# A change to a kernel

A Trainium2 kernel in Tile for eight cores. Each change is traced through the code before it is run; then its result is given, and at the end why.

## The inputs

From the reference program:

~~~python
kernel_name = 'mk_conv_attn_hybrid_d2_conv_nchw2048_r4_cdaf0f'
~~~

The reference program's inputs, by name, type and shape, before any split over the cores:

~~~text
x: bfloat16 [8, 512, 16, 16]
L0_conv_cfc_w: bfloat16 [512, 3]
L0_conv_bn_w: bfloat16 [512]
L0_conv_bn_b: bfloat16 [512]
L1_attn_w_q: bfloat16 [512, 512]
L1_attn_w_k: bfloat16 [512, 512]
L1_attn_w_v: bfloat16 [512, 512]
L1_attn_w_o: bfloat16 [512, 512]
L1_ffn_gate_w: bfloat16 [8, 512]
L1_ffn_wg: bfloat16 [8, 512, 256]
L1_ffn_wu: bfloat16 [8, 512, 256]
L1_ffn_wd: bfloat16 [8, 256, 512]
L1_ffn_sg: bfloat16 [512, 512]
L1_ffn_su: bfloat16 [512, 512]
L1_ffn_sd: bfloat16 [512, 512]
~~~

## The kernel

This version passes the check below.

~~~python
import numpy as np
import concourse.bass as bass
from concourse import mybir
F32 = mybir.dt.float32
BF16 = mybir.dt.bfloat16
ALU = mybir.AluOpType
ACT = mybir.ActivationFunctionType
AX = mybir.AxisListType
NT = 33
GRID = np.round(0.5 * np.sinh(np.linspace(-1, 1, NT + 1) * np.arcsinh(130.0)) * 64) / 64
SC = float(1.0 / np.sqrt(32.0) / 30.0)
BIG = 1e12
def input_shard_spec():
    return {"x": (("core_a", "core_b", "hbm"), None, None, None)}
def _const_table():
    w = np.diff(GRID)
    first = lambda a: np.concatenate([a[:1], np.diff(a), [0.0]])
    dT = np.concatenate([GRID[:1], np.diff(GRID)])
    dT[-1] = 0.0
    rows = np.concatenate([GRID, dT, first(NT / w)[: NT + 1], first(w / NT**3)[: NT + 1], np.arange(NT + 1)])
    rows = np.repeat(rows.reshape(1, -1), 128, 0)
    ph = np.repeat(np.array([[0.5, 0.5, 0.5, 0.5, -0.5]]), 128, 0)
    return np.concatenate([rows, ph], 1).astype(np.float32)
def kernel(tc, ins, outs):
    nc = tc.nc
    out = outs[0]
    tab = _const_table()
    NC_ = tab.shape[1]
    V, G, A, PE = nc.vector, nc.gpsimd, nc.scalar, nc.tensor
    with (
        tc.sbuf_pool(name="sb", bufs=1) as sb,
        tc.sbuf_pool(name="moe", bufs=4) as mp,
        tc.psum_pool(name="ps", bufs=1) as ps,
        tc.manual_schedule(
            engines={
                mybir.EngineType.PE,
                mybir.EngineType.Activation,
                mybir.EngineType.DVE,
                mybir.EngineType.Pool,
            }
        ),
    ):
        _cnt = [0]
        def T(shape, dt, name):
            return sb.tile(shape, dt, name=name)
        def PP(tag="a", bufs=4, dt=F32):
            _cnt[0] += 1
            n = 512 if dt == F32 else 1024
            return ps.tile([128, n], dt, name=f"p{tag}{_cnt[0]}", tag=tag, bufs=bufs)
        def GU(dt=F32):
            return PP("gu", 3, dt)
        xt = T([128, 4, 256], BF16, "xt")
        nc.sync.dma_start(out=xt[:], in_=ins["x"].rearrange("b (p k) h w -> p (b k) (h w)", k=4))
        ct = T([128, NC_], F32, "ct")
        nc.sync.dma_start(out=ct[:], in_=nc.inline_tensor(tab, name="ctab")[:, :])
        wnat = {}
        wna = [sb.tile([128, 2, 2048], BF16, name=f"wna{i}", tag=f"wn{i}") for i in range(2)]
        for n in ("q", "k", "v"):
            wnat[n] = wna["qkv".index(n) // 2][:, "qkv".index(n) % 2, :].rearrange("p (g i) -> p g i", g=4)
            nc.sync.dma_start(out=wnat[n], in_=ins["L1_attn_w_" + n].rearrange("(g p) i -> p g i", p=128))
        cw3 = T([128, 4, 3], BF16, "cw3")
        nc.sync.dma_start(out=cw3[:], in_=ins["L0_conv_cfc_w"].rearrange("(p k) j -> p k j", k=4))
        bnw = T([128, 4], BF16, "bnw")
        bnb = T([128, 4], BF16, "bnb")
        nc.sync.dma_start(out=bnw[:], in_=ins["L0_conv_bn_w"].rearrange("(p k) -> p k", k=4))
        nc.sync.dma_start(out=bnb[:], in_=ins["L0_conv_bn_b"].rearrange("(p k) -> p k", k=4))
        wnat["o"] = wna[1][:, 1, :].rearrange("p (g i) -> p g i", g=4)
        nc.sync.dma_start(out=wnat["o"], in_=ins["L1_attn_w_o"].rearrange("(p k) i -> p k i", k=4))
        gwn = T([8, 512], BF16, "gwn")
        nc.sync.dma_start(out=gwn[:], in_=ins["L1_ffn_gate_w"][:, :])
        sgu = {}
        for n in ("sg", "su"):
            sgu[n] = T([128, 4, 512], BF16, n)
            nc.sync.dma_start(out=sgu[n][:], in_=ins["L1_ffn_" + n].rearrange("(p k) i -> p k i", k=4))
        sd = T([128, 4, 512], BF16, "sd")
        nc.sync.dma_start(out=sd[:], in_=ins["L1_ffn_sd"].rearrange("(t p) h -> p t h", p=128))
        wg, wu, wd = [], [], []
        for e in range(8):
            wg.append(T([128, 4, 256], BF16, f"wg{e}"))
            wu.append(T([128, 4, 256], BF16, f"wu{e}"))
            wd.append(T([128, 2, 512], BF16, f"wd{e}"))
            nc.sync.dma_start(out=wg[e][:], in_=ins["L1_ffn_wg"][e].rearrange("(p k) i -> p k i", k=4))
            nc.sync.dma_start(out=wu[e][:], in_=ins["L1_ffn_wu"][e].rearrange("(p k) i -> p k i", k=4))
            nc.sync.dma_start(out=wd[e][:], in_=ins["L1_ffn_wd"][e].rearrange("(t p) h -> p t h", p=128))
        thr0, dT, dI, dW, iota = [ct[:, i * (NT + 1) : (i + 1) * (NT + 1)] for i in range(5)]
        pexp = ct[:, 5 * (NT + 1) : 5 * (NT + 1) + 5]
        mhalf = pexp[:, 4:5]
        warm = T([128, 1], F32, "warm")
        G.memset(warm[:], 0.0)
        A.activation(warm[:], warm[:], ACT.Tanh)
        onesb = T([128, 128], BF16, "onesb")
        G.memset(onesb[:], 1.0)
        identf = T([128, 128], F32, "identf")
        G.memset(identf[:], 1.0)
        G.affine_select(identf[:], identf[:], [[-1, 128]], ALU.is_equal, 0.0, base=0, channel_multiplier=1)
        ident = identf[:]
        bdt = T([128, 32, 4], F32, "bdt")
        G.memset(bdt[:], 1.0 / 4096.0)
        G.affine_select(bdt[:], bdt[:], [[-4, 32], [0, 4]], ALU.is_ge, 0.0, base=0, channel_multiplier=1)
        G.affine_select(bdt[:], bdt[:], [[4, 32], [0, 4]], ALU.is_ge, 0.0, base=3, channel_multiplier=-1)
        bd = bdt[:].rearrange("p a b -> p (a b)")
        identb = T([128, 128], BF16, "identb")
        G.tensor_copy(identb[:], ident)
        onesm = T([128, 128], BF16, "onesm")
        G.memset(onesm[:], 1.0 / 512.0)
        maskb = T([128, 128], BF16, "maskb")
        G.memset(maskb[:], 0.0)
        G.affine_select(maskb[:], maskb[:], [[-1, 128]], ALU.is_ge, -1e30, base=0, channel_multiplier=1)
        vaug = [T([128, 16, 33], BF16, f"va{i}") for i in range(2)]
        for i in range(2):
            G.memset(vaug[i][:, :, 32:33], 1.0)
        def dummy(n):
            d = PP("y", 1)
            for _ in range(n):
                PE.matmul(d[:, 0:128], lhsT=onesb[:], rhs=onesb[:], start=True, stop=True, skip_group_check=True)
        st = T([128, 2, 4], F32, "st")
        U01 = T([128, 2, 4], F32, "U01")
        U = T([128, 3, 4], F32, "U")
        junk = T([128, 256], BF16, "junk")
        for k in range(4):
            A.activation(junk[:], xt[:, k, :], ACT.Square, accum_out=st[:, 1, k : k + 1])
        V.tensor_reduce(out=st[:, 0, :], in_=xt[:], axis=AX.X, op=ALU.add)
        V.tensor_reduce(out=U01[:, 1, :], in_=xt[:], axis=AX.X, op=ALU.max)
        gst = PP()
        PE.matmul(gst[:, 0:8], lhsT=bd, rhs=st[:].rearrange("p a k -> p (a k)"), start=True, stop=True)
        pw = T([128, 5], F32, "pw")
        cv = T([128, 4], F32, "cv")
        V.scalar_tensor_tensor(cv[:], st[:, 0, :], -1.0 / 256.0, st[:, 0, :], ALU.mult, ALU.mult)
        V.tensor_scalar(U01[:, 0, :], st[:, 0, :], 1.0 / 256.0, None, ALU.mult)
        V.tensor_tensor(cv[:], st[:, 1, :], cv[:], ALU.add)
        gs = T([128, 2], F32, "gs")
        V.tensor_reduce(out=gs[:], in_=gst[:, 0:8].rearrange("p (a k) -> p a k", a=2), axis=AX.X, op=ALU.add)
        gm = gs[:, 0:1]
        ngm = T([128, 1], F32, "ngm")
        V.tensor_reduce(out=ngm[:], in_=gst[:, 0:4], axis=AX.X, op=ALU.add, negate=True)
        V.tensor_scalar(pw[:, 0:4], cv[:], 1.0 / 255.0, 0.0, ALU.mult, ALU.max)
        gv = T([128, 1], F32, "gv")
        V.scalar_tensor_tensor(gv[:], ngm[:], gm, gs[:, 1:2], ALU.mult, ALU.add)
        V.tensor_scalar(pw[:, 4:5], gv[:], 0.0, 1e-5, ALU.max, ALU.add)
        pr = T([128, 5], F32, "pr")
        G.tensor_tensor(pr[:], pw[:], pexp, ALU.pow)
        cstd = pr[:, 0:4]
        rstd = pr[:, 4:5]
        V.tensor_scalar(U[:, 0:2, :], U01[:], gm, rstd, ALU.subtract, ALU.mult)
        V.tensor_scalar(U[:, 2, :], cstd, rstd, None, ALU.mult)
        hr = T([128, 2], F32, "hr")
        G.tensor_scalar(hr[:, 0:1], rstd, 0.5, 0.0, ALU.mult, ALU.add)
        G.tensor_scalar(hr[:, 1:2], rstd, 0.5, 1.0, ALU.mult, ALU.add)
        cwb3 = T([128, 3, 4], F32, "cwb3")
        bns = T([128, 4], F32, "bns")
        G.tensor_scalar(bns[:], bnw[:], float(1.0 / np.sqrt(1.0 + 1e-5)), 0.0, ALU.mult, ALU.add)
        G.tensor_tensor(
            cwb3[:], cw3[:].rearrange("p k j -> p j k"), bns[:].unsqueeze(1).to_broadcast([128, 3, 4]), ALU.mult
        )
        gz = T([128, 4, 4], F32, "gz")
        G.tensor_copy(gz[:, 3, :], bnb[:])
        wT = {n: T([128, 4, 512], BF16, "wT" + n) for n in "qkv"}
        woT = T([128, 4, 512], BF16, "woT")
        wos = T([128, 4], F32, "wos")
        womb = T([128, 4], BF16, "womb")
        gateT = T([128, 4, 8], BF16, "gateT")
        def tr_qkv(n, kk):
            pt = GU(BF16)
            for k2 in range(2):
                for g in range(4):
                    PE.transpose(
                        pt[:, k2 * 512 + g * 128 : k2 * 512 + (g + 1) * 128],
                        wnat[n][:, g, kk * 2 + k2 :: 4],
                        identb[:],
                    )
            A.copy(wT[n][:, 2 * kk : 2 * kk + 2, :], pt[:])
        def tr_o(gg):
            pt = GU(BF16)
            for g2 in range(2):
                g = gg * 2 + g2
                for k in range(4):
                    PE.transpose(
                        pt[:, g2 * 512 + k * 128 : g2 * 512 + (k + 1) * 128],
                        wnat["o"][:, k, g * 128 : (g + 1) * 128],
                        identb[:],
                    )
                A.activation(
                    woT[:, g, :], pt[:, g2 * 512 : (g2 + 1) * 512], ACT.Identity, bias=wos[:, g : g + 1]
                )
        def tr_gate():
            pt = GU(BF16)
            for k in range(4):
                PE.transpose(pt[:, k * 8 : (k + 1) * 8], gwn[:, k::4], identb[0:8, 0:8])
            A.copy(gateT[:], pt[:, 0:32])
        def wo_mean():
            wp = PP()
            for g in range(4):
                for k in range(4):
                    PE.matmul(
                        wp[:, g : g + 1],
                        lhsT=wnat["o"][:, k, g * 128 : (g + 1) * 128],
                        rhs=onesm[:, 0:1],
                        start=k == 0,
                        stop=k == 3,
                    )
            A.activation(wos[:], wp[:, 0:4], ACT.Copy, scale=-1.0)
            A.copy(womb[:], wp[:, 0:4])
        tr_qkv("q", 0)
        tr_qkv("q", 1)
        tr_qkv("k", 0)
        fill = [
            [lambda: tr_qkv("k", 1)],
            [lambda: tr_qkv("v", 0)],
            [wo_mean, lambda: tr_qkv("v", 1)],
            [lambda: tr_o(0)],
        ]
        nd = [6, 8, 8, 2]
        Uf = U[:].rearrange("p j k -> p (j k)")
        v = Uf
        m = None
        for r in range(4):
            n0, n = (0, NT + 1) if r in (0, 3) else (1, NT)
            thr = (thr0 if r == 0 else iota)[:, n0 : n0 + n]
            cmpt = T([128, 12, n], BF16, f"cmpt{r}")
            V.tensor_tensor(
                cmpt[:],
                v.unsqueeze(2).to_broadcast([128, 12, n]),
                thr.unsqueeze(1).to_broadcast([128, 12, n]),
                ALU.is_le,
            )
            cnt = PP()
            for c in range(12):
                PE.matmul(cnt[:, 0:n], lhsT=onesb[:], rhs=cmpt[:, c, :], start=c == 0, stop=c == 11)
            for f in fill[r]:
                f()
            dummy(nd[r])
            mj = T([128, NT + 1], F32, f"mj{r}")
            vn = T([128, 12], F32, f"v{r}")
            if r == 0:
                ls = T([128, 3], F32, "ls")
                for i, tb in enumerate((dT, dI, dW)):
                    V.scalar_tensor_tensor(
                        mj[:], cnt[:, 0:n], 767.5, tb, ALU.is_lt, ALU.mult, accum_out=ls[:, i : i + 1]
                    )
                    if i == 1:
                        V.tensor_scalar(vn[:], v, ls[:, 0:1], ls[:, 1:2], ALU.subtract, ALU.mult)
                w3 = T([128, 1], F32, "w3")
                G.tensor_tensor(w3[:], ls[:, 2:3], ls[:, 2:3], ALU.mult)
                G.tensor_tensor(w3[:], w3[:], ls[:, 2:3], ALU.mult)
                cws = T([128, 3, 4], F32, "cws")
                G.tensor_scalar(cws[:], cwb3[:], w3[:], 0.0, ALU.mult, ALU.add)
                v = vn[:]
            else:
                m = T([128, 1], F32, f"m{r}")
                V.tensor_scalar(mj[:, 0:n], cnt[:, 0:n], 767.5, 0.0, ALU.is_lt, ALU.add, accum_out=m[:])
                if r < 3:
                    V.tensor_scalar(vn[:], v, m[:], float(NT), ALU.subtract, ALU.mult)
                    v = vn[:]
        ab = T([128, 2, 12], F32, "ab")
        V.tensor_scalar(ab[:, 0, :], v, m[:], -BIG, ALU.is_gt, ALU.mult)
        V.tensor_scalar(ab[:, 1, :], v, m[:], -BIG, ALU.is_le, ALU.mult)
        V.tensor_tensor(ab[:, 0, :], ab[:, 0, :], v, ALU.add)
        V.tensor_tensor(ab[:, 1, :], ab[:, 1, :], v, ALU.subtract)
        abm = T([128, 2], F32, "abm")
        V.tensor_reduce(out=abm[:], in_=ab[:], axis=AX.X, op=ALU.max)
        abp = PP()
        for i in range(2):
            PE.matmul(
                abp[:, i * 128 : (i + 1) * 128],
                lhsT=abm[:, i : i + 1].to_broadcast([128, 128]),
                rhs=ident,
                start=True,
                stop=True,
            )
        tr_o(1)
        tr_gate()
        dummy(24)
        sel = T([128, 1], F32, "sel")
        mk = T([128, NT + 1], F32, "mk")
        V.tensor_scalar(mk[:], cnt[:, 0 : NT + 1], 768.0, 0.0, ALU.is_equal, ALU.add, accum_out=sel[:])
        V.tensor_scalar(sel[:], sel[:], 1.0, -0.5, ALU.min, ALU.mult)
        AB = T([128, 2], F32, "AB")
        V.tensor_reduce(out=AB[:], in_=abp[:, 0:256].rearrange("p (a t) -> p a t", a=2), axis=AX.X, op=ALU.max)
        dab = T([128, 1], F32, "dab")
        V.tensor_scalar(dab[:], AB[:, 0:1], AB[:, 1:2], sel[:], ALU.add, ALU.mult)
        d1 = T([128, 3, 4], F32, "d1")
        V.tensor_scalar(d1[:], v.rearrange("p (j k) -> p j k", j=3), AB[:, 0:1], dab[:], ALU.subtract, ALU.subtract)
        d2 = T([128, 3, 4], F32, "d2")
        de = T([128, 3, 4], F32, "de")
        V.tensor_tensor(de[:], d1[:], cws[:], ALU.mult)
        V.tensor_tensor(d2[:], d1[:], d1[:], ALU.mult)
        V.tensor_tensor(gz[:, 0:3, :], d2[:], de[:], ALU.mult)
        z = T([128, 4], F32, "z")
        V.tensor_reduce(out=z[:], in_=gz[:].rearrange("p j k -> p k j"), axis=AX.X, op=ALU.add)
        th = T([128, 4], F32, "th")
        A.activation(th[:], z[:], ACT.Tanh, scale=0.5)
        avb = T([128, 2, 4], F32, "avb")
        av, bv = avb[:, 0, :], avb[:, 1, :]
        V.tensor_scalar(av, th[:], hr[:, 0:1], hr[:, 1:2], ALU.mult, ALU.add)
        V.tensor_scalar(bv, av, 1.0, ngm[:], ALU.subtract, ALU.mult)
        avh = T([128, 2, 4], BF16, "avh")
        V.tensor_scalar(avh[:], avb[:], 1.0 / 512.0, None, ALU.mult)
        t1f = [T([128, 4, 128], F32, f"t1f{i}") for i in range(2)]
        c1f = [T([128, 4, 128], F32, f"c1f{i}") for i in range(2)]
        msb = [T([128, 128], F32, f"msb{i}") for i in range(2)]
        cb1 = [[T([128, 2, 128], BF16, f"c1b{i}{h}") for h in range(2)] for i in range(2)]
        Ms = {}
        def t1_part(i, k, eng):
            sl = slice(i * 128, (i + 1) * 128)
            if eng == "V":
                V.tensor_scalar(
                    t1f[i][:, k, :], xt[:, k, sl], avb[:, 0, k : k + 1], avb[:, 1, k : k + 1], ALU.mult, ALU.add
                )
            else:
                A.activation(
                    t1f[i][:, k, :], xt[:, k, sl], ACT.Identity, scale=avb[:, 0, k : k + 1], bias=avb[:, 1, k : k + 1]
                )
        def mean1(i, tag, bufs):
            sl = slice(i * 128, (i + 1) * 128)
            M = PP(tag, bufs)
            Ms[i] = M
            for k in range(4):
                PE.matmul(
                    M[:, 0:128],
                    lhsT=avh[:, 0, k : k + 1].to_broadcast([128, 128]),
                    rhs=xt[:, k, sl],
                    start=k == 0,
                    stop=False,
                )
            for k in range(4):
                PE.matmul(
                    M[:, 0:128],
                    lhsT=avh[:, 1, k : k + 1].to_broadcast([128, 128]),
                    rhs=onesb[:],
                    start=False,
                    stop=k == 3,
                )
        def center1(i, h):
            V.tensor_tensor(
                cb1[i][h][:],
                t1f[i][:, 2 * h : 2 * h + 2, :],
                Ms[i][:, 0:128].unsqueeze(1).to_broadcast([128, 2, 128]),
                ALU.subtract,
            )
        def c1res(i):
            G.tensor_tensor(c1f[i][:], t1f[i][:], msb[i][:].unsqueeze(1).to_broadcast([128, 4, 128]), ALU.subtract)
        def dm(t, n):
            for _ in range(n):
                PE.matmul(t[:, 384:512], lhsT=onesb[:], rhs=onesb[:], start=True, stop=True, skip_group_check=True)
        sq1 = [T([128, 4, 128], BF16, f"sq1{i}") for i in range(2)]
        sq2 = [T([128, 4, 128], BF16, f"sq2{i}") for i in range(2)]
        rcs, rps, vps = {}, {}, {}
        def var_mm(key, sq, tag="a", bufs=4):
            vp = PP(tag, bufs)
            vps[key] = vp
            for k in range(4):
                PE.matmul(vp[:, 0:1], lhsT=sq[:, k, :], rhs=onesm[:, 0:1], start=k == 0, stop=k == 3)
        def var_pow(key):
            ve = T([128, 1], F32, f"ve{key}")
            V.tensor_scalar(ve[:], vps[key][:, 0:1], 1e-5, None, ALU.add)
            rc = T([128, 1], F32, f"rc{key}")
            G.tensor_tensor(rc[:], ve[:], mhalf, ALU.pow)
            rcs[key] = rc
        def row_mm(key, tag="a", bufs=4):
            rp = PP(tag, bufs)
            PE.matmul(rp[:, 0:128], lhsT=rcs[key][:].to_broadcast([128, 128]), rhs=ident, start=True, stop=True)
            rps[key] = rp
        qT = [T([128, 4, 128], BF16, f"qT{i}") for i in range(2)]
        kT = [T([128, 4, 128], BF16, f"kT{i}") for i in range(2)]
        rr = [T([128, 128], F32, f"rr{i}") for i in range(2)]
        pj = {}
        def proj(i, n, tag="a", bufs=4):
            pp = PP(tag, bufs)
            pj[n, i] = pp
            c = lambda k: cb1[i][k // 2][:, k % 2, :]
            if n == "v":
                for k in range(4):
                    PE.matmul(pp[:], lhsT=c(k), rhs=wT["v"][:, k, :], start=k == 0, stop=k == 3)
                return
            for k in range(4):
                for g in range(4):
                    PE.matmul(
                        pp[:, g * 128 : (g + 1) * 128],
                        lhsT=wT[n][:, k, g * 128 : (g + 1) * 128],
                        rhs=c(k),
                        start=k == 0 and g == 0,
                        stop=k == 3,
                        skip_group_check=True,
                    )
        def evac(i, n):
            if n == "v":
                A.activation(
                    vaug[i][:, :, 0:32], pj[n, i][:].rearrange("p (h d) -> p h d", h=16), ACT.Copy, scale=rcs[1, i][:]
                )
            else:
                V.tensor_tensor(
                    (qT if n == "q" else kT)[i][:],
                    pj[n, i][:].rearrange("p (g t) -> p g t", g=4),
                    rr[i][:].unsqueeze(1).to_broadcast([128, 4, 128]),
                    ALU.mult,
                )
        mx = [T([128, i + 1, 16], F32, f"mx{i}") for i in range(2)]
        tt = [sb.tile([128, i + 1, 16, 128], F32, name=f"tt{i}") for i in range(2)]
        tm = [T([128, 16], BF16, f"tm{i}") for i in range(2)]
        P = [T([128, i + 1, 16, 128], BF16, f"P{i}") for i in range(2)]
        bk = {}
        def st_mask(i, jj, tag="a", bufs=4):
            bk["st", i, i, jj] = PP(tag, bufs)
            PE.matmul(
                bk["st", i, i, jj][:],
                lhsT=identb[:],
                rhs=maskb[:].unsqueeze(1).to_broadcast([128, 4, 128]),
                start=True,
                stop=False,
                skip_group_check=True,
            )
        def st_mm(i, j, jjs, tag="a", bufs=4):
            for jj in jjs:
                if ("st", i, j, jj) not in bk:
                    bk["st", i, j, jj] = PP(tag, bufs)
            for g in range(4):
                for jj in jjs:
                    PE.matmul(
                        bk["st", i, j, jj][:, g * 128 : (g + 1) * 128],
                        lhsT=qT[i][32 * jj : 32 * jj + 32, g, :],
                        rhs=kT[j][32 * jj : 32 * jj + 32, g, :],
                        start=j != i,
                        stop=True,
                        skip_group_check=True,
                    )
        def st_max(i, j, jj):
            V.tensor_reduce(
                out=mx[i][:, j, 4 * jj : 4 * jj + 4],
                in_=bk["st", i, j, jj][:].rearrange("p (g t) -> p g t", g=4),
                axis=AX.X,
                op=ALU.max,
            )
        def ts_mm(i, j, jjs, tags):
            for jj, (tag, bufs) in zip(jjs, tags):
                bk["ts", i, j, jj] = PP(tag, bufs)
            for g in range(4):
                for jj in jjs:
                    PE.matmul(
                        bk["ts", i, j, jj][:, g * 128 : (g + 1) * 128],
                        lhsT=kT[j][32 * jj : 32 * jj + 32, g, :],
                        rhs=qT[i][32 * jj : 32 * jj + 32, g, :],
                        start=True,
                        stop=True,
                        skip_group_check=True,
                    )
        def ts_tanh(i, j, jj):
            A.activation(
                tt[i][:, j, 4 * jj : 4 * jj + 4, :],
                bk["ts", i, j, jj][:].rearrange("p (g t) -> p g t", g=4),
                ACT.Tanh,
                scale=SC,
            )
        def tmax(i, jjs):
            sl = slice(4 * jjs[0], 4 * jjs[-1] + 4)
            if i == 1:
                V.tensor_tensor(mx[1][:, 0, sl], mx[1][:, 0, sl], mx[1][:, 1, sl], ALU.max)
            A.activation(tm[i][:, sl], mx[i][:, 0, sl], ACT.Tanh, scale=SC)
        def bc_mm(i, jj):
            bc = PP()
            bk["bc", i, jj] = bc
            for g in range(4):
                PE.matmul(
                    bc[:, g * 128 : (g + 1) * 128],
                    lhsT=tm[i][:, 4 * jj + g : 4 * jj + g + 1].to_broadcast([128, 128]),
                    rhs=identb[:],
                    start=True,
                    stop=True,
                )
        def sub(i, jj):
            sl = tt[i][:, :, 4 * jj : 4 * jj + 4, :]
            V.tensor_tensor(
                sl,
                sl,
                bk["bc", i, jj][:].rearrange("p (g t) -> p g t", g=4).unsqueeze(1).to_broadcast([128, i + 1, 4, 128]),
                ALU.subtract,
            )
        def expo(i, jj):
            A.activation(
                P[i][:, :, 4 * jj : 4 * jj + 4, :], tt[i][:, :, 4 * jj : 4 * jj + 4, :], ACT.Exp, scale=30.0
            )
            dl = P[i][:, i, 4 * jj : 4 * jj + 4, :]
            G.affine_select(dl, dl, [[0, 4], [1, 128]], ALU.is_ge, 0.0, base=0, channel_multiplier=-1)
        an = [T([128, 4, 4, 32], BF16, f"an{i}") for i in range(2)]
        aT = [T([128, 4, 128], BF16, f"aT{i}") for i in range(2)]
        rs = [T([128, 16], F32, f"rs{i}") for i in range(2)]
        c2f = [T([128, 4, 128], F32, f"c2f{i}") for i in range(2)]
        tl = [T([128, 4, 128], BF16, f"tl{i}") for i in range(2)]
        def pv(i, b):
            O = PP()
            bk["O", i, b] = O
            O3 = O[:, 0:264].rearrange("p (h d) -> p h d", h=8)
            for h8 in range(8):
                hp = b * 8 + h8
                h = 4 * (hp % 4) + hp // 4
                for j in range(i + 1):
                    PE.matmul(O3[:, h8, :], lhsT=P[i][:, j, hp, :], rhs=vaug[j][:, h, :], start=j == 0, stop=j == i)
        def norm(i, b):
            O = bk["O", i, b]
            V.reciprocal(rs[i][:, 8 * b : 8 * b + 8], O[:, 0:264].rearrange("p (h d) -> p h d", h=8)[:, :, 32])
            V.tensor_tensor(
                an[i][:].rearrange("p g jj d -> p jj g d")[:, 2 * b : 2 * b + 2, :, :],
                O[:, 0:264].rearrange("p (jj g d) -> p jj g d", jj=2, g=4)[:, :, :, 0:32],
                rs[i][:, 8 * b : 8 * b + 8]
                .rearrange("p (jj g) -> p jj g", jj=2)
                .unsqueeze(3)
                .to_broadcast([128, 2, 4, 32]),
                ALU.mult,
            )
        def tra(i):
            pt = PP(dt=BF16)
            for g in range(4):
                PE.transpose(pt[:, g * 128 : (g + 1) * 128], an[i][:, g, :, :].rearrange("p jj d -> p (jj d)"), identb[:])
            A.copy(aT[i][:], pt[:, 0:512])
        def wo_mm(i):
            W = PP()
            bk["W", i] = W
            for k in range(4):
                for g in range(4):
                    PE.matmul(
                        W[:, k * 128 : (k + 1) * 128],
                        lhsT=woT[:, g, k * 128 : (k + 1) * 128],
                        rhs=aT[i][:, g, :],
                        start=g == 0,
                        stop=g == 3,
                    )
        def wr_mm(i):
            wr = PP()
            bk["wr", i] = wr
            for g in range(4):
                PE.matmul(
                    wr[:, 0:128],
                    lhsT=womb[:, g : g + 1].to_broadcast([128, 128]),
                    rhs=aT[i][:, g, :],
                    start=g == 0,
                    stop=g == 3,
                )
        def center2(i, h):
            sl = slice(2 * h, 2 * h + 2)
            V.tensor_tensor(
                c2f[i][:, sl, :],
                bk["W", i][:, h * 256 : (h + 1) * 256].rearrange("p (k t) -> p k t", k=2),
                c1f[i][:, sl, :],
                ALU.add,
            )
            A.activation(sq2[i][:, sl, :], c2f[i][:, sl, :], ACT.Square)
        def scale2(i, h):
            sl = slice(2 * h, 2 * h + 2)
            V.tensor_tensor(
                tl[i][:, sl, :],
                c2f[i][:, sl, :],
                rps[2, i][:, 0:128].unsqueeze(1).to_broadcast([128, 2, 128]),
                ALU.mult,
            )
        c2b = [T([128, 4, 128], BF16, f"c2b{i}") for i in range(2)]
        c2l = [T([128, 4, 128], BF16, f"c2l{i}") for i in range(2)]
        cw = [T([128, 8], BF16, f"cw{i}") for i in range(2)]
        cwb = [T([128, 8, 128], BF16, f"cwb{i}") for i in range(2)]
        x2 = [T([128, 4, 128], F32, f"x2{i}") for i in range(2)]
        mr = [T([128, 128], F32, f"mr{i}") for i in range(2)]
        def split2(i):
            A.copy(c2b[i][:], c2f[i][:])
            G.tensor_tensor(c2l[i][:], c2f[i][:], c2b[i][:], ALU.subtract)
        def logits_mm(i):
            lgp = PP()
            bk["lg", i] = lgp
            for n, t in enumerate((c2b[i], c2l[i])):
                for k in range(4):
                    PE.matmul(
                        lgp[:, 0:8], lhsT=t[:, k, :], rhs=gateT[:, k, :], start=n + k == 0, stop=n == 1 and k == 3
                    )
        rt = {}
        def route_a(i):
            l = T([128, 8], F32, f"lg{i}")
            V.tensor_scalar(l[:], bk["lg", i][:, 0:8], rcs[2, i][:], None, ALU.mult)
            m8 = T([128, 8], F32, f"m8{i}")
            V.max(out=m8[:], in_=l[:])
            nm = T([128, 1], F32, f"nm{i}")
            V.tensor_scalar(nm[:], m8[:, 0:1], -1.0, None, ALU.mult)
            ex = T([128, 8], F32, f"ex{i}")
            A.activation(ex[:], l[:], ACT.Exp, bias=nm[:])
            rt[i] = (l, m8, ex)
        def route_b(i):
            l, m8, ex = rt[i]
            em = T([128, 8], F32, f"em{i}")
            es = T([128, 1], F32, f"es{i}")
            V.scalar_tensor_tensor(em[:], l[:], m8[:, 1:2], ex[:], ALU.is_ge, ALU.mult, accum_out=es[:])
            er = T([128, 1], F32, f"er{i}")
            V.reciprocal(er[:], es[:])
            V.tensor_scalar(cw[i][:], em[:], er[:], 0.5, ALU.mult, ALU.mult)
        def cwb_mm(i, h):
            cp = PP()
            for e in range(4):
                PE.matmul(
                    cp[:, e * 128 : (e + 1) * 128],
                    lhsT=cw[i][:, 4 * h + e : 4 * h + e + 1].to_broadcast([128, 128]),
                    rhs=identb[:],
                    start=True,
                    stop=True,
                )
            A.copy(cwb[i][:, 4 * h : 4 * h + 4, :], cp[:])
        def resid2(i):
            V.tensor_tensor(mr[i][:], bk["wr", i][:, 0:128], msb[i][:], ALU.add)
            G.tensor_tensor(x2[i][:], c2f[i][:], mr[i][:].unsqueeze(1).to_broadcast([128, 4, 128]), ALU.add)
        mine0 = T([128, 4, 128], BF16, "mine0")
        mine1 = [T([128, 128], BF16, f"mine1{k}") for k in range(4)]
        every0 = sb.tile([128, 8, 512], BF16, name="every0", tag="wn0")
        every1t = sb.tile([128, 4, 8, 128], BF16, name="every1", tag="wn1")
        every1 = [every1t[:, k, :, :] for k in range(4)]
        GW = [
            (
                lambda k, it, s=s: sgu["sg"][:, k, (2 * s + it) * 128 : (2 * s + it + 1) * 128],
                lambda k, it, s=s: sgu["su"][:, k, (2 * s + it) * 128 : (2 * s + it + 1) * 128],
                lambda it, k, s=s: sd[:, 2 * s + it, k::4],
                None,
            )
            for s in range(2)
        ] + [
            (
                lambda k, it, e=e: wg[e][:, k, it * 128 : (it + 1) * 128],
                lambda k, it, e=e: wu[e][:, k, it * 128 : (it + 1) * 128],
                lambda it, k, e=e: wd[e][:, it, k::4],
                e,
            )
            for e in range(8)
        ]
        gus, hs = {}, {}
        def up(i, e):
            gw, uw, _, _ = GW[e]
            gu = GU()
            gus[i, e] = gu
            for half, w in enumerate((gw, uw)):
                for it in range(2):
                    for k in range(4):
                        PE.matmul(
                            gu[:, (half * 2 + it) * 128 : (half * 2 + it + 1) * 128],
                            lhsT=w(k, it),
                            rhs=tl[i][:, k, :],
                            start=k == 0,
                            stop=k == 3,
                        )
        aas = {}
        def act_a(i, e):
            gu = gus[i, e]
            th_ = mp.tile([128, 256], BF16, name="th_", bufs=3)
            A.activation(th_[:], gu[:, 0:256], ACT.Tanh, scale=0.5)
            a_ = mp.tile([128, 256], BF16, name="a_", bufs=3)
            V.scalar_tensor_tensor(a_[:], th_[:], 1.0, gu[:, 0:256], ALU.add, ALU.mult)
            aas[i, e] = a_
        def act_b(i, e):
            gu = gus[i, e]
            a_ = aas[i, e]
            ce = GW[e][3]
            h_ = mp.tile([128, 2, 128], BF16, name="h_", bufs=11)
            if ce is None:
                V.scalar_tensor_tensor(h_[:], a_[:], 0.5, gu[:, 256:512], ALU.mult, ALU.mult)
            else:
                b_ = mp.tile([128, 2, 128], BF16, name="b_", bufs=3)
                if i == 0 and 2 <= e <= 5:
                    u_ = mp.tile([128, 256], BF16, name="u_", bufs=2)
                    A.copy(u_[:], gu[:, 256:512])
                    G.tensor_tensor(b_[:], a_[:], u_[:], ALU.mult)
                else:
                    V.tensor_tensor(b_[:], a_[:], gu[:, 256:512], ALU.mult)
                G.tensor_tensor(h_[:], b_[:], cwb[i][:, ce, :].unsqueeze(1).to_broadcast([128, 2, 128]), ALU.mult)
            hs[i, e] = h_
        def send0():
            with tc.collective(replica_groups=[list(range(8))], shared_outs=[every0[:]], sems=1) as cc:
                (recv,) = cc.sems
                cc.remote_dma_broadcast_einops(
                    every0[:], mine0[:].rearrange("p k t -> p (k t)"), remote_sem=recv, repeat="R p f -> S p R f"
                )
                cc.wait_inc(recv, 16, acquire=[every0[:]])
            ov = out.rearrange("r (p k) h w -> p r k (h w)", k=4)
            for k in range(4):
                nc.sync.dma_start(out=ov[:, :, k, 0:128], in_=every0[:, :, k * 128 : (k + 1) * 128])
        E_ = mybir.EngineType
        Y4 = [("y", 1), ("gu", 3), ("gu", 3), ("gu", 3)]
        t1_part(0, 0, "V")
        t1_part(0, 1, "A")
        t1_part(0, 2, "V")
        t1_part(0, 3, "A")
        mean1(0, "y", 1)
        center1(0, 0)
        center1(0, 1)
        for h in range(2):
            A.activation(sq1[0][:, 2 * h : 2 * h + 2, :], cb1[0][h][:], ACT.Square)
        A.copy(msb[0][:], Ms[0][:, 0:128])
        proj(0, "q")
        var_mm((1, 0), sq1[0])
        mean1(1, "y", 1)
        proj(0, "k")
        for k in range(4):
            t1_part(1, k, "V" if k < 2 else "A")
        var_pow((1, 0))
        center1(1, 0)
        center1(1, 1)
        row_mm((1, 0))
        A.copy(rr[0][:], rps[1, 0][:, 0:128])
        A.copy(msb[1][:], Ms[1][:, 0:128])
        proj(0, "v", "gu", 3)
        evac(0, "q")
        evac(0, "k")
        for jj in range(4):
            st_mask(0, jj)
        evac(0, "v")
        c1res(0)
        st_mm(0, 0, range(4))
        ts_mm(0, 0, range(4), [("gu", 3)] * 3 + [("y", 1)])
        for jj in range(4):
            st_max(0, 0, jj)
            ts_tanh(0, 0, jj)
            tmax(0, [jj])
        for h in range(2):
            A.activation(sq1[1][:, 2 * h : 2 * h + 2, :], cb1[1][h][:], ACT.Square)
        proj(1, "q", "gu", 3)
        bc_mm(0, 0)
        bc_mm(0, 1)
        bc_mm(0, 2)
        sub(0, 0)
        expo(0, 0)
        sub(0, 1)
        var_mm((1, 1), sq1[1], "gu", 3)
        bc_mm(0, 3)
        expo(0, 1)
        proj(1, "k", "gu", 3)
        sub(0, 2)
        var_pow((1, 1))
        expo(0, 2)
        sub(0, 3)
        expo(0, 3)
        row_mm((1, 1), "y", 1)
        pv(0, 0)
        dm(bk["O", 0, 0], 4)
        A.copy(rr[1][:], rps[1, 1][:, 0:128])
        norm(0, 0)
        evac(1, "q")
        pv(0, 1)
        norm(0, 1)
        proj(1, "v", "gu", 3)
        tra(0)
        evac(1, "k")
        evac(1, "v")
        dm(bk["O", 0, 1], 6)
        wo_mm(0)
        ts_mm(1, 0, range(4), Y4)
        ts_tanh(1, 0, 0)
        st_mm(1, 0, [0, 1])
        center2(0, 0)
        center2(0, 1)
        ts_tanh(1, 0, 1)
        st_max(1, 0, 0)
        var_mm((2, 0), sq2[0])
        dm(vps[2, 0], 8)
        var_pow((2, 0))
        st_max(1, 0, 1)
        ts_tanh(1, 0, 2)
        ts_tanh(1, 0, 3)
        split2(0)
        row_mm((2, 0))
        wr_mm(0)
        ts_mm(1, 1, range(4), Y4)
        scale2(0, 0)
        scale2(0, 1)
        for jj in range(4):
            ts_tanh(1, 1, jj)
        st_mm(1, 0, [2, 3])
        st_max(1, 0, 2)
        st_max(1, 0, 3)
        c1res(1)
        Y = PP("y", 1)
        def down0(e):
            for it in range(2):
                for k in range(4):
                    PE.matmul(
                        Y[:, k * 128 : (k + 1) * 128],
                        lhsT=GW[e][2](it, k),
                        rhs=hs[0, e][:, it, :],
                        start=e == 0 and it == 0 and k == 0,
                        stop=False,
                        skip_group_check=True,
                    )
        def stp(jj):
            st_mask(1, jj[0])
            st_mask(1, jj[1])
            st_mm(1, 1, jj)
            st_max(1, 1, jj[0])
            st_max(1, 1, jj[1])
        L = lambda f, *a: (lambda: f(*a))
        mid = {
            0: [L(stp, [0, 1])],
            1: [L(stp, [2, 3])],
            2: [L(tmax, 1, [0, 1, 2, 3]), L(bc_mm, 1, 0), L(sub, 1, 0)],
            3: [L(bc_mm, 1, 1), L(sub, 1, 1)],
            4: [L(bc_mm, 1, 2), L(sub, 1, 2)],
            5: [L(bc_mm, 1, 3), L(sub, 1, 3)],
            7: [L(norm, 1, 0)],
            8: [L(norm, 1, 1)],
        }
        end = {
            0: [L(logits_mm, 0), L(route_a, 0)],
            1: [L(route_b, 0)],
            2: [L(cwb_mm, 0, 0), L(cwb_mm, 0, 1)],
            3: [L(expo, 1, 0), L(down0, 0)],
            4: [L(expo, 1, 1), L(down0, 1)],
            5: [L(expo, 1, 2), L(down0, 2)],
            6: [L(expo, 1, 3), L(resid2, 0), L(down0, 3), L(pv, 1, 0)],
            7: [L(down0, 4), L(pv, 1, 1)],
            8: [L(down0, 5)],
            9: [L(tra, 1), L(down0, 6), L(wo_mm, 1), L(center2, 1, 0), L(center2, 1, 1), L(wr_mm, 1), L(down0, 7)],
            10: [
                L(var_mm, (2, 1), sq2[1]),
                L(var_pow, (2, 1)),
                L(split2, 1),
                L(down0, 8),
                L(row_mm, (2, 1)),
                L(scale2, 1, 0),
                L(scale2, 1, 1),
                L(down0, 9),
            ],
        }
        for s_ in range(11):
            if s_ < 10:
                up(0, s_)
            if 1 <= s_ <= 10:
                act_a(0, s_ - 1)
            for f in mid.get(s_, []):
                f()
            if 1 <= s_ <= 10:
                act_b(0, s_ - 1)
            for f in end.get(s_, []):
                f()
        V.tensor_tensor(mine0[:], Y[:].rearrange("p (k t) -> p k t", k=4), x2[0][:], ALU.add)
        tail1 = {
            1: [L(logits_mm, 1), L(route_a, 1)],
            2: [L(route_b, 1)],
            5: [L(resid2, 1)],
        }
        send0()
        for s_ in range(11):
            if s_ < 10:
                up(1, s_)
            if s_ >= 1:
                act_a(1, s_ - 1)
                if s_ == 3:
                    cwb_mm(1, 0)
                    cwb_mm(1, 1)
                act_b(1, s_ - 1)
            for f in tail1.get(s_, []):
                f()
        Yk = [PP("y", 1) if k == 0 else PP() for k in range(4)]
        def down1(k, es):
            for e in es:
                for it in range(2):
                    PE.matmul(
                        Yk[k][:, 0:128],
                        lhsT=GW[e][2](it, k),
                        rhs=hs[1, e][:, it, :],
                        start=e == 0 and it == 0,
                        stop=e == 9 and it == 1,
                        skip_group_check=True,
                    )
        def fin(k):
            V.tensor_tensor(mine1[k][:], Yk[k][:, 0:128], x2[1][:, k, :], ALU.add)
        down1(0, range(9))
        down1(1, range(5))
        down1(0, [9])
        fin(0)
        down1(1, range(5, 10))
        fin(1)
        down1(2, range(10))
        fin(2)
        down1(3, range(10))
        fin(3)
        ov = out.rearrange("r (p k) h w -> p r k (h w)", k=4)
        with tc.collective(replica_groups=[list(range(8))], shared_outs=[every1t[:]], sems=4) as cc:
            for k in range(4):
                cc.remote_dma_broadcast_einops(
                    every1[k], mine1[k][:], remote_sem=cc.sems[k], repeat="R p f -> S p R f"
                )
            for k in range(4):
                cc.wait_inc(cc.sems[k], 16, acquire=[every1[k]])
        for k in range(4):
            (nc.sync, nc.scalar)[k % 2].dma_start(out=ov[:, :, k, 128:256], in_=every1[k])
~~~

## The check

Each version is built for the chip and then run in the instruction-level simulator with its race detector on. The run must end, and the outputs must be finite and agree with the reference within bounds. A version can fail by a data race, a semaphore race, a deadlock, NaN or inf, wrong values, a read of memory that it has not written, or a refusal by the build. The simulator fills memory that was never written with NaN and refuses most reads of bytes that still belong to an earlier tile. Tile gives a tile its slot at its first write; tiles of one tag take their slots in the order in which the code first writes them, while other ready work may be reordered; a deadlock over slots is found when the kernel is built. The race detector takes semaphore waits and drains, with what follows from them, as order. Queue order serves between TensorE's matmuls and transposes, except in the row-tile case below; on another engine it does not order a compute instruction's write after an earlier compute instruction's read, whatever the distance. It also counts as data races, when nothing orders them, two engines on one PSUM bank and 32-partition quadrant, reads included; two matmuls from different row tiles of one tiling mode into one bank and quadrant; and two Pool instructions in which different Q7 cores both read or both write the same 16 partitions, the cores being counted from each operand's start partition. A wait on an engine's compute instruction covers its earlier compute instructions. Most reads of SBUF or PSUM bytes last written under another tensor's name are refused, padding included.

## Change 1, to the kernel above

~~~diff
--- before.py
+++ after.py
@@ -179,6 +179,8 @@
                         wnat["o"][:, k, g * 128 : (g + 1) * 128],
                         identb[:],
                     )
+            for g2 in range(2):
+                g = gg * 2 + g2
                 A.activation(
                     woT[:, g, :], pt[:, g2 * 512 : (g2 + 1) * 512], ACT.Identity, bias=wos[:, g : g + 1]
                 )
@@ -269,7 +271,7 @@
             )
         tr_o(1)
         tr_gate()
-        dummy(24)
+        dummy(26)
         sel = T([128, 1], F32, "sel")
         mk = T([128, NT + 1], F32, "mk")
         V.tensor_scalar(mk[:], cnt[:, 0 : NT + 1], 768.0, 0.0, ALU.is_equal, ALU.add, accum_out=sel[:])
@@ -655,7 +657,7 @@
                 V.scalar_tensor_tensor(h_[:], a_[:], 0.5, gu[:, 256:512], ALU.mult, ALU.mult)
             else:
                 b_ = mp.tile([128, 2, 128], BF16, name="b_", bufs=3)
-                if i == 0 and 2 <= e <= 5:
+                if i == 0 and 2 <= e <= 4:
                     u_ = mp.tile([128, 256], BF16, name="u_", bufs=2)
                     A.copy(u_[:], gu[:, 256:512])
                     G.tensor_tensor(b_[:], a_[:], u_[:], ALU.mult)
@@ -679,7 +681,7 @@
         t1_part(0, 1, "A")
         t1_part(0, 2, "V")
         t1_part(0, 3, "A")
-        mean1(0, "y", 1)
+        mean1(0, "a", 4)
         center1(0, 0)
         center1(0, 1)
         for h in range(2):
@@ -697,7 +699,10 @@
         row_mm((1, 0))
         A.copy(rr[0][:], rps[1, 0][:, 0:128])
         A.copy(msb[1][:], Ms[1][:, 0:128])
+        for h in range(2):
+            A.activation(sq1[1][:, 2 * h : 2 * h + 2, :], cb1[1][h][:], ACT.Square)
         proj(0, "v", "gu", 3)
+        var_mm((1, 1), sq1[1], "gu", 3)
         evac(0, "q")
         evac(0, "k")
         for jj in range(4):
@@ -706,64 +711,60 @@
         c1res(0)
         st_mm(0, 0, range(4))
         ts_mm(0, 0, range(4), [("gu", 3)] * 3 + [("y", 1)])
+        var_pow((1, 1))
         for jj in range(4):
             st_max(0, 0, jj)
             ts_tanh(0, 0, jj)
             tmax(0, [jj])
-        for h in range(2):
-            A.activation(sq1[1][:, 2 * h : 2 * h + 2, :], cb1[1][h][:], ACT.Square)
         proj(1, "q", "gu", 3)
         bc_mm(0, 0)
         bc_mm(0, 1)
         bc_mm(0, 2)
+        row_mm((1, 1), "y", 1)
         sub(0, 0)
         expo(0, 0)
+        bc_mm(0, 3)
         sub(0, 1)
-        var_mm((1, 1), sq1[1], "gu", 3)
-        bc_mm(0, 3)
+        A.copy(rr[1][:], rps[1, 1][:, 0:128])
         expo(0, 1)
         proj(1, "k", "gu", 3)
         sub(0, 2)
-        var_pow((1, 1))
         expo(0, 2)
         sub(0, 3)
         expo(0, 3)
-        row_mm((1, 1), "y", 1)
+        evac(1, "q")
         pv(0, 0)
-        dm(bk["O", 0, 0], 4)
-        A.copy(rr[1][:], rps[1, 1][:, 0:128])
+        dm(bk["st", 0, 0, 0], 6)
         norm(0, 0)
-        evac(1, "q")
         pv(0, 1)
         norm(0, 1)
         proj(1, "v", "gu", 3)
         tra(0)
         evac(1, "k")
         evac(1, "v")
-        dm(bk["O", 0, 1], 6)
+        for jj in (0, 1):
+            st_mm(1, 0, [jj])
         wo_mm(0)
+        st_max(1, 0, 0)
         ts_mm(1, 0, range(4), Y4)
-        ts_tanh(1, 0, 0)
-        st_mm(1, 0, [0, 1])
+        dm(bk["O", 0, 1], 8)
         center2(0, 0)
         center2(0, 1)
+        ts_tanh(1, 0, 0)
+        st_max(1, 0, 1)
+        var_mm((2, 0), sq2[0])
+        dm(bk["O", 0, 1], 14)
+        var_pow((2, 0))
         ts_tanh(1, 0, 1)
-        st_max(1, 0, 0)
-        var_mm((2, 0), sq2[0])
-        dm(vps[2, 0], 8)
-        var_pow((2, 0))
-        st_max(1, 0, 1)
         ts_tanh(1, 0, 2)
+        split2(0)
         ts_tanh(1, 0, 3)
-        split2(0)
         row_mm((2, 0))
-        wr_mm(0)
-        ts_mm(1, 1, range(4), Y4)
         scale2(0, 0)
         scale2(0, 1)
-        for jj in range(4):
-            ts_tanh(1, 1, jj)
+        wr_mm(0)
         st_mm(1, 0, [2, 3])
+        dm(bk["O", 0, 1], 8)
         st_max(1, 0, 2)
         st_max(1, 0, 3)
         c1res(1)
@@ -779,42 +780,44 @@
                         stop=False,
                         skip_group_check=True,
                     )
-        def stp(jj):
-            st_mask(1, jj[0])
-            st_mask(1, jj[1])
-            st_mm(1, 1, jj)
-            st_max(1, 1, jj[0])
-            st_max(1, 1, jj[1])
+        def st11(jj):
+            st_mask(1, jj)
+            st_mm(1, 1, [jj])
+        def sub2(jj):
+            bc_mm(1, jj)
+            sub(1, jj)
         L = lambda f, *a: (lambda: f(*a))
+        A2 = [("a", 4)] * 4
         mid = {
-            0: [L(stp, [0, 1])],
-            1: [L(stp, [2, 3])],
-            2: [L(tmax, 1, [0, 1, 2, 3]), L(bc_mm, 1, 0), L(sub, 1, 0)],
-            3: [L(bc_mm, 1, 1), L(sub, 1, 1)],
-            4: [L(bc_mm, 1, 2), L(sub, 1, 2)],
-            5: [L(bc_mm, 1, 3), L(sub, 1, 3)],
-            7: [L(norm, 1, 0)],
-            8: [L(norm, 1, 1)],
+            0: [L(st11, 0), L(st11, 1), L(st11, 2), L(st11, 3)] + [L(st_max, 1, 1, j) for j in range(4)],
+            1: [L(ts_mm, 1, 1, [0, 1], A2), L(ts_tanh, 1, 1, 0), L(ts_tanh, 1, 1, 1)],
+            2: [L(tmax, 1, [0, 1, 2, 3]), L(sub2, 0), L(ts_mm, 1, 1, [2, 3], A2)],
+            3: [L(cwb_mm, 0, 0), L(cwb_mm, 0, 1), L(sub2, 1), L(ts_tanh, 1, 1, 2), L(sub2, 2)],
+            4: [L(sub2, 3)],
+            7: [L(norm, 1, 1)],
         }
         end = {
-            0: [L(logits_mm, 0), L(route_a, 0)],
-            1: [L(route_b, 0)],
-            2: [L(cwb_mm, 0, 0), L(cwb_mm, 0, 1)],
-            3: [L(expo, 1, 0), L(down0, 0)],
-            4: [L(expo, 1, 1), L(down0, 1)],
-            5: [L(expo, 1, 2), L(down0, 2)],
-            6: [L(expo, 1, 3), L(resid2, 0), L(down0, 3), L(pv, 1, 0)],
-            7: [L(down0, 4), L(pv, 1, 1)],
-            8: [L(down0, 5)],
-            9: [L(tra, 1), L(down0, 6), L(wo_mm, 1), L(center2, 1, 0), L(center2, 1, 1), L(wr_mm, 1), L(down0, 7)],
-            10: [
+            1: [L(logits_mm, 0), L(route_a, 0)],
+            2: [L(route_b, 0), L(expo, 1, 0), L(ts_tanh, 1, 1, 3)],
+            3: [L(expo, 1, 1), L(down0, 0)],
+            4: [L(expo, 1, 2), L(expo, 1, 3), L(down0, 1)],
+            5: [L(resid2, 0), L(down0, 2), L(pv, 1, 0), L(norm, 1, 0)],
+            6: [L(down0, 3), L(pv, 1, 1)],
+            7: [L(down0, 4)],
+            8: [L(tra, 1), L(down0, 5), L(wo_mm, 1), L(center2, 1, 0), L(center2, 1, 1)],
+            9: [
                 L(var_mm, (2, 1), sq2[1]),
                 L(var_pow, (2, 1)),
+                L(down0, 6),
+                L(wr_mm, 1),
+                L(down0, 7),
+            ],
+            10: [
                 L(split2, 1),
-                L(down0, 8),
                 L(row_mm, (2, 1)),
                 L(scale2, 1, 0),
                 L(scale2, 1, 1),
+                L(down0, 8),
                 L(down0, 9),
             ],
         }
~~~

### Trace

**Step 1. Hunks, in order.**
- `tr_o`: both `g2` transpose groups come first, then both `A.activation` evacuations. One gu tile.
- `dummy(26)`: two more matmuls into a y tile.
- `2 <= e <= 4`: expert slot 5 multiplies straight from PSUM on VectorE.
- `mean1(0, "a", 4)`: `Ms[0]` moves from tag y to tag a.
- The `sq1[1]` squares and `var_mm((1, 1), ..., "gu", 3)` move up beside `proj(0, "v")`.
- `var_pow((1, 1))` now follows `ts_mm(0, 0)`. `row_mm((1, 1))`, the `rr[1]` copy and `evac(1, "q")` move up.
- `dm` targets become `bk["st",0,0,0]` and, three times, `bk["O",0,1]`. `st_mm(1,0,...)` is split; `ts_mm(1,1)` leaves this place.
- `mid`/`end`: `st11` for four jj, `ts_mm(1,1)` on tag a, and `cwb_mm`, `sub2`, `pv`, `norm`, `tra`, `wo_mm` and the rest moved between trips.

**Step 2. `tr_o`.** Does the second loop have its own `g`? Yes, `g = gg * 2 + g2` is repeated. `pt` is 1024 bf16 values, 2 KiB, one bank, in two halves of 512, and each half is written by four 128-column transposes. The runs are even and contiguous, so the paired-slot transpose write is harmless. `wos` comes from `wo_mean` in `fill[2]`, before `tr_o(0)` in `fill[3]`.

**Step 3. Tag a up to the mask.** The order is `Ms[0]`, q0, var(1,0), k0, row(1,0), then st 0..3. The fifth tile needs a release: `Ms[0]` is last read by `A.copy(msb[0][:], Ms[0][:, 0:128])`, which is earlier in the code. The four st tiles need q0, k0, row(1,0) and var(1,0) gone; `evac(0, "q")`, `evac(0, "k")`, the `rr[0]` copy and `var_pow((1, 0))` all precede them.

**Step 4. Tag gu at `ts_mm(0, 0, ...)`.** Live are v0 and var(1,1); the call wants three gu slots plus y. v0 is freed by `evac(0, "v")`. The third slot needs var(1,1), whose only reader is `V.tensor_scalar(ve[:], vps[key]...)` in `var_pow((1, 1))`, written after `ts_mm`. Is that a cycle? VectorE before it holds `evac(0, "q")` and `evac(0, "k")`, which need `rr[0]` and finished projections. `var_mm((1,1))` precedes `ts_mm` on TensorE and needs `sq1[1]`, whose squares need `center1(1, *)`, already issued. Nothing in that chain needs `ts_mm`, so TensorE stalls and VectorE frees the slot. It rests on work of another engine being taken ahead of the blocked write.

**Step 5. `dm(bk["st", 0, 0, 0], 6)` after `pv(0, 0)`.** This keeps st 0 alive. Tag a then has three cycling slots: bc 0,1,2 take those of st 1,2,3 after their `st_max`. bc 3 needs bc 0, read by `sub(0, 0)`, which is earlier. `pv(0, 0)` needs bc 1, freed by `sub(0, 1)`. `pv(0, 1)` needs bc 2, bc 3 or st 0, all released by earlier code. The dm write follows `st_max(0,0,0)`, a same-tile dependence, and nothing reads the tile later. y: row(1,1) follows ts jj 3, read by `ts_tanh(0,0,3)`, earlier.

**Step 6. `O(0,1)` held to the last dm.** Sequence on tag a: O(0,1), tra, st(1,0,0), st(1,0,1), W0. tra leaves at its copy, which `wo_mm(0)` needs anyway. Four are live. `var_mm((2,0))` takes st(1,0,0)'s slot, since `st_max(1, 0, 0)` precedes it. row(2,0) takes one from W0 or st(1,0,1). Then wr0, st(1,0,2), st(1,0,3): with O(0,1) that is four, so row(2,0) must go; `scale2(0, 0)` and `scale2(0, 1)` are earlier and depend on nothing later. The last `dm(bk["O", 0, 1], 8)` writes a tile that still owns its slot. Columns 384:512 do not overlap the 264 that `norm` reads, and Tile orders same-bank accesses by two engines in one tensor.

**Step 7. Row tiles.** `st_mm(1, 0, [jj])` writes a separate bank per jj; so do the `ts_mm` pairs. A slot passing to another row tile passes through a reader on VectorE or ScalarE. After dm the next writer may differ in mode, 128 rows against 32; the race rule names different row tiles of one mode. In `st11`, the mask starts the bank, and `start=j != i` is False, so each jj accumulates in its own bank. The Trainium skill's PSUM page says a start clears bits only in the bank written; four open banks are independent.

**Step 8. Trip s_=0.** wr0 is live until `resid2(0)`. Three slots remain, and `st11` wants four before any `st_max(1, 1, j)`. The fourth mask waits for `st_max(1,1,0)`, later in code. VectorE before it has only `st_max(1,0,2)` and `st_max(1,0,3)`; its input is already issued. It closes like step 4. `up(0,0)` needs gu from `ts_tanh(1,0,1..3)`, earlier.

**Step 9. Trips 1 to 4.** s_=1: ts(1,1,0), ts(1,1,1) and lg, plus wr0, make four. s_=2: `tmax` needs all eight `st_max`, all earlier. `sub(1,0)` reads `tt[1]` for both j; `ts_tanh(1,1,0)` ran at s_=1. Then bc 0, ts 2, ts 3, wr0: four, with lg released by `route_a`. s_=3: cwb needs `cw[0]` from `route_b` at s_=2. Slots are wr0, ts 2 (until its tanh later in this list) and two others; ts 3 goes by `ts_tanh(1,1,3)` at the end of s_=2. cwb 0 and 1 are copied out, bc 1 follows, then `ts_tanh(1,1,2)`, then `sub2(2)`, its tanh already written. `act_b(0, 2)` reads `cwb[0]` after both copies. s_=4: `sub2(3)` reads jj 3, written at s_=2.

**Step 10. Trips 5 to 10.** `pv(1,0)` at 5 needs `expo(1,0)` and `expo(1,1)`, from 2 and 3; `pv(1,1)` at 6 needs those of 4. `norm(1,1)` at 7 precedes `tra(1)` at 8. `var_mm((2,1))` at 9 reads squares from `center2` at 8. down0(7) at 9 reads h from `act_b(0,7)` at 8; down0(9) at 10 reads that of 10. Every e from 0 to 9 appears once. `scale2(1, *)` precedes `up(1, 0)`; wr1 lives to `resid2(1)`, leaving three slots for lg and cwb, each read promptly. The y tile `Y` first writes at s_=3, after ts(1,0,0) was read.

**Step 11. `2 <= e <= 4`.** `V.tensor_tensor(b_[:], a_[:], gu...)` has one PSUM input, within the PSUM page's limit of one. The GpSimd instructions moved still start at partition 0 and touch no PSUM.

**Step 12. Weighing.** No missing writer, open race or cyclic slot wait was found. The riskiest accesses are the two late releases: `ts_mm(0,0)`'s third gu slot, closed by `var_pow((1, 1))`, and the fourth `st11`, closed by `L(st_max, 1, 1, j)`. Both releases run on VectorE without needing the blocked TensorE write. The forecast is a pass, with a slot deadlock at build as the main remaining risk.

Verdict before the run: it passes the check (chance of passing: 80 in 100).

### Result

The version passed the check.

## Why change 1 passed

A near version read memory that it had not written, or went out of bounds:

~~~text
concourse.bass_interp.WorkerFailure: Worker process crashed during simulation: 1 (exit code 1), 2 (exit code 1), 3 (exit code 1), 4 (exit code 1), 5 (exit code 1), 6 (exit code 1), 7 (exit code 1), 8 (exit code 1)
Worker 1 raised RuntimeError: Attempt to read data for sbuf tensor cwb0_573 (id: 145) accessed memory that's uninitialized
(The other workers' errors are in this exception's `raised`, and on stderr.)
~~~

From that version to this one:

~~~diff
--- before.py
+++ after.py
@@ -793,5 +793,5 @@
             1: [L(ts_mm, 1, 1, [0, 1], A2), L(ts_tanh, 1, 1, 0), L(ts_tanh, 1, 1, 1)],
             2: [L(tmax, 1, [0, 1, 2, 3]), L(sub2, 0), L(ts_mm, 1, 1, [2, 3], A2)],
-            3: [L(sub2, 1), L(ts_tanh, 1, 1, 2), L(sub2, 2)],
+            3: [L(cwb_mm, 0, 0), L(cwb_mm, 0, 1), L(sub2, 1), L(ts_tanh, 1, 1, 2), L(sub2, 2)],
             4: [L(sub2, 3)],
             7: [L(norm, 1, 1)],
@@ -800,5 +800,5 @@
             1: [L(logits_mm, 0), L(route_a, 0)],
             2: [L(route_b, 0), L(expo, 1, 0), L(ts_tanh, 1, 1, 3)],
-            3: [L(cwb_mm, 0, 0), L(cwb_mm, 0, 1), L(expo, 1, 1), L(down0, 0)],
+            3: [L(expo, 1, 1), L(down0, 0)],
             4: [L(expo, 1, 2), L(expo, 1, 3), L(down0, 1)],
             5: [L(resid2, 0), L(down0, 2), L(pv, 1, 0), L(norm, 1, 0)],
~~~

The easiest break is the per-token expert weight `cwb[0]`. In trip s_=3 the loop runs `act_a(0, 2)`, then `mid[3]`, then `act_b(0, 2)`, then `end[3]`. `GW[2]` is the first routed expert, so its `ce` is 0, and `act_b(0, 2)` is the first reader of `cwb[0]`, through `cwb[i][:, ce, :]` in the `G.tensor_tensor` that makes `h_`. The only writers are the `A.copy(cwb[i][:, 4 * h : 4 * h + 4, :], cp[:])` lines of `cwb_mm`.

The kernel before the change had both `cwb_mm` calls in `end[2]`, one trip ahead. The version that passed has them at the head of `mid[3]`: `3: [L(cwb_mm, 0, 0), L(cwb_mm, 0, 1), ...`, after `route_b` in `end[2]` has filled `cw[0]` and before `act_b(0, 2)`. The near version left them in `end[3]`, after that read. Tile orders accesses as the code issues them, so a read issued before any write has no producer to wait for. Hence worker 1's message about `cwb0_573`, uninitialized; all eight workers crashed. The message does not name the reading instruction, but that multiply is the only read of `cwb[0]` issued before the copies. The rule comes from the message and the loop's code.

The late slot releases also held: the PSUM read of `var_pow((1, 1))` and `st_max(1, 1, 0)` run on VectorE without needing the blocked matmuls.

The trace in hindsight. The forecast was right. Step 9 decided it: "`act_b(0, 2)` reads `cwb[0]` after both copies" is exactly what the near version broke. Recounted: ten `down0` calls, eight `st_max` before `tmax`, and four tag-a tiles at s_=1 all agree with the code. Step 12 ranked the two slot releases as riskiest and passed over the `cwb` order, which the near run shows to be one position from failing. Steps 4 and 8 leaned on VectorE work being taken ahead of a blocked TensorE write; the build's success settles both doubts in the simulator. The version itself was not run on a chip.

To carry over. When calls move between the `mid` and `end` lists of a software-pipelined loop, place each producer against the fixed calls between the lists, at the first trip that reads its buffer: a first write issued after the read in the same trip leaves that read with no producer to wait for.
